# A change to a kernel

A Trainium2 kernel in raw Bass. Each change is traced through the code before it is run; then its result is given, and at the end why.

## The inputs

From the reference program:

~~~python
kernel_name = 'mk_vit_tower_postln_d1_tok_img1024_r4_734a75'
~~~

The reference program's inputs, by name, type and shape:

~~~text
x: float32 [32, 3, 96, 96]
L0_tok_W: float32 [256, 768]
L0_tok_b: float32 [256]
L0_tok_cls_token: float32 [1, 1, 256]
L0_tok_pos_embedding: float32 [1, 37, 256]
L0_attn_Wp: float32 [256, 40]
L0_attn_bp: float32 [40]
L0_attn_Wv: float32 [256, 256]
L0_attn_Wo: float32 [256, 256]
L0_ffn_ln_gamma: float32 [256]
L0_ffn_ln_beta: float32 [256]
L0_ffn_fc1_q: int32 [256, 1024]
L0_ffn_fc1_scales: float32 [2, 1024]
L0_ffn_fc1_bias: float32 [1024]
L0_ffn_fc2_q: int32 [1024, 256]
L0_ffn_fc2_scales: float32 [8, 256]
L0_ffn_fc2_bias: float32 [256]
~~~

## The kernel

This version passes the check below. Parts that the changes do not touch are left out, as marked.

~~~python
from contextlib import ExitStack
import concourse.bass as bass
from concourse import mybir
ALU = mybir.AluOpType
ACT = mybir.ActivationFunctionType
F32 = mybir.dt.float32
BF16 = mybir.dt.bfloat16
I32 = mybir.dt.int32
EPS = 1e-5
MASKED = -1e4
ZERO_POINT = 128.0
def vit_block(nc, x, tok_W, tok_b, cls_token, pos, Wp, bp, Wv, Wo, ln_gamma, ln_beta,
              fc1_q, fc1_scales, fc1_bias, fc2_q, fc2_scales, fc2_bias, out):
    B, C, IMG, _ = x.shape
    D, PATCH_DIM = tok_W.shape
    T = pos.shape[1]
    NP = T - 1
    PATCH = 16
    GRID = IMG // PATCH
    KT = PATCH_DIM // 128
    E2 = D // 128
    HALF = B // 2
    HR = HALF * GRID
    HD = Wp.shape[1]
    H = 8
    DEPTH = HD // H
    DH = D // H
    NTOK = B * T
    IT = 3
    R = IT * T
    TILES = -(-B // IT)
    CI = 8
    CHUNKS = B // CI
    CP, CT = CI * NP, CI * T
    F = fc1_q.shape[1]
    FB = F // 128
    FQ = FB // 2
    G1, G2 = fc1_scales.shape[0], fc2_scales.shape[0]
    BR = HD // 4
    UROWS = HD * T
    PARTS = 3
    HALF_AT = 64
    def images(t):
        return min(IT, B - t * IT) if isinstance(t, int) else IT
    def rows(t):
        return images(t) * T
# ... lines 47 to 50 left out
    with ExitStack() as ctx:
        def sb(name, shape, dt=F32):
            return ctx.enter_context(nc.sbuf_tensor(name, shape, dt))
        def ps(name, shape):
            return ctx.enter_context(nc.psum_tensor(name, shape, F32))
        def sem(name):
            return ctx.enter_context(nc.semaphore(name))
        bank_bc = ps("bank_bc", [128, 2, 512])
        bank_cd = ps("bank_cd", [128, 2, 512])
        bank_ctx, bank_turn = bank_cd[:, 0, :], bank_cd[:, 1, :]
        bank_y = ps("bank_y", [128, 512])
        bank_z = ps("bank_z", [128, 512])
        bank_v = ps("bank_v", [128, 512])
        bank_o = ps("bank_o", [128, 512])
        ident = sb("ident", [128, 128])
        x_rows_all = sb("x_rows", [128, 2 * C * PATCH * IMG])
        x_rows = x_rows_all[0:HR, :].rearrange("p (n k) -> p n k", n=2 * C)
        xT = sb("xT", [128, KT, B * NP])
        w_rows = sb("w_rows", [128, E2, PATCH_DIM])
        wT = sb("wT", [128, KT, D])
        pos_rows = sb("pos_rows", [T, D])
# ... lines 72 to 75 left out
        posb = sb("posb", [128, E2, T])
        hT = sb("hT", [128, E2, NTOK])
        hT_proj = sb("hT_proj", [128, E2, R])
        hT_res = sb("hT_res", [128, E2, R])
        wvp = sb("wvp", [128, E2, D + HD])
        wp_dh = sb("wp_dh", [128, E2, HD])
        bp_half = sb("bp_half", [HD, 1])
        bp_row = sb("bp_row", [1, HD])
        bp_row_dh = sb("bp_row_dh", [1, HD])
        ones_row = sb("ones_row", [1, 128])
        path_f = sb("path_f", [HD, CT])
        path_rest = sb("path_rest", [HD, CT])
# ... lines 88 to 93 stand in the diff
        own_image = sb("own_image", [128, IT])
        horner = sb("horner", [128, 2, H * T])
        sim = sb("sim", [128, H, T])
        probs = sb("probs", [128, H, IT, T])
        v_ones = sb("v_ones", [128, H, DH + 1])
        recip = sb("recip", [128, H])
        ctx_rows = sb("ctx_rows", [128, D])
        ctxT = sb("ctxT", [128, E2, R])
        wo = sb("wo", [128, E2, D])
# ... lines 103 to 108 left out
        assert TILES * D <= 2 * PATCH * IMG
        patches = sb("patches", [128, 2 * PATCH * IMG])
        x_pat = patches[0:HR, :].rearrange("p (n g k) -> p n g k", n=2, g=GRID)
        h2 = patches[:, 0:TILES * D].rearrange("p (t d) -> p t d", t=TILES)
        n2 = sb("n2", [128, D])
        hnT = sb("hnT", [128, E2, NTOK])
        q1 = sb("q1", [128, G1, F], I32)
        q2 = sb("q2", [128, G2, D], I32)
        s1 = sb("s1", [128, G1, F])
        s2 = sb("s2", [128, G2, D])
# ... lines 119 to 131 stand in the diff
        fvar = sb("fvar", [128, 1])
        frstd = sb("frstd", [128, 1])
        fin = sb("fin", [128, D])
        path_dram = nc.dram_tensor("path_dram", (2, PARTS, HALF, HD, T), BF16, kind="Internal").ap()
        w_in = sem("w_in")
        x_in = [sem(f"x_in{i}") for i in range(2 * C)]
        par_in = sem("par_in")
        mats_in = sem("mats_in")
        q_in = sem("q_in")
        bias_in = sem("bias_in")
        consts = sem("consts")
        bias_step = sem("bias_step")
        colwise = sem("colwise")
        wT_psum = sem("wT_psum")
        wT_ready = sem("wT_ready")
# ... lines 147 to 149 left out
        xT_psum = sem("xT_psum")
        xT_dve = sem("xT_dve")
        xT_act = sem("xT_act")
        tok_psum = sem("tok_psum")
        hT_ready = sem("hT_ready")
        cls_ready = sem("cls_ready")
        path_psum = sem("path_psum")
        path_f_ready = sem("path_f_ready")
# ... lines 158 to 163 stand in the diff
        hT_proj_in = sem("hT_proj_in")
        hT_res_in = sem("hT_res_in")
        proj_done = sem("proj_done")
# ... lines 167 to 195 left out
        res_ready = sem("res_ready")
        fmv_ready = sem("fmv_ready")
        frstd_step = sem("frstd_step")
# ... lines 199 to 205 stand in the diff
        def image_rows(ap, n):
            return ap.rearrange("p (b t) -> p b t", t=n)
        def spread(ap, n):
            return ap.rearrange("p (o t) -> p o t", o=1).broadcast_to([ap.shape[0], n, ap.shape[1]])
        block = ctx.enter_context(nc.Block())
        @block.sync
        def _(sp):
            sp.dma_start(w_rows[:], tok_W.rearrange("(e p) k -> p e k", p=128)).then_inc(w_in, 16)
            for half in range(2):
                for c in range(C):
                    n = half * C + c
                    src = x[half * HALF:(half + 1) * HALF, c].rearrange("b (g i) w -> b g (i w)", i=PATCH)
                    sp.dma_start(x_rows[:, n, :], src).then_inc(x_in[n], 16)
            sp.dma_start(wvp[:, :, 0:D], Wv.rearrange("(e p) n -> p e n", p=128)).then_inc(mats_in, 16)
            sp.dma_start(wo[:], Wo.rearrange("(e p) n -> p e n", p=128)).then_inc(mats_in, 16)
            sp.wait_ge(bias_step, 1)
            for part in range(PARTS):
# ... lines 223 to 237 stand in the diff
                             path_dram[half].rearrange("n b r t -> (n b) (r t)")).then_inc(q_parts_in, 16)
            def load_proj(t):
                if counts(t):
                    sp.wait_ge(proj_done, t)
                sp.dma_start(hT_proj[:, :, 0:rows(t)],
                             hT[:, :, bass.ds(t * R, rows(t))]).then_inc(hT_proj_in, 16)
            def load_res(t):
                if counts(t):
                    sp.wait_ge(wo_done, t)
                sp.dma_start(hT_res[:, :, 0:rows(t)],
                             hT[:, :, bass.ds(t * R, rows(t))]).then_inc(hT_res_in, 16)
            def store(t):
                n = rows(t)
                sp.wait_ge(fin_ready, t + 1)
                sp.dma_start(out_flat[bass.ds(t * R, n), :], fin[0:n, :]).then_inc(stored, 16)
            def slot(t):
                if there(t + 2):
                    load_proj(t + 2)
                if there(t):
                    load_res(t)
                if there(t - 4):
                    store(t - 4)
            sp.wait_ge(hT_ready, E2)
# ... lines 261 to 283 stand in the diff
                slot(t)
            sp.wait_ge(stored, 16 * TILES)
        @block.gpsimd
        def _(pool):
            def const(ins):
                ins.then_inc(consts, 1)
            const(pool.memset(ident[:], 1.0))
# ... lines 291 to 322 stand in the diff
            bias_step_done(pool.memset(ones_bf[:], 1.0))
            bias_step_done(pool.memset(half_bf[:], 0.5))
            def bias_split():
                pool.wait_ge(bias_in, 2 * PARTS * 16)
                bias_step_done(pool.tensor_copy(bias_parts[:], bias_f))
                pool.wait_ge(bias_step, 4)
                bias_step_done(pool.tensor_tensor(bias_rest, bias_f, bias_parts[:], ALU.subtract))
                pool.wait_ge(bias_step, 5)
                bias_step_done(pool.tensor_copy(bias_mid[:], bias_rest))
                pool.wait_ge(bias_step, 6)
                bias_step_done(pool.tensor_copy(bias_parts[32:64], bias_mid[32:64]))
                pool.wait_ge(bias_step, 7)
                bias_step_done(pool.tensor_tensor(bias_parts[64:96], bias_rest[64:96], bias_mid[64:96], ALU.subtract))
                pool.wait_ge(bias_step, 8)
            def last_agreement(t):
                n = rows(t)
                pool.wait_ge(uB_done, t + 1)
                pool.tensor_tensor(agree[0:n, 4 * H:5 * H, :], agree[0:n, 4 * H:5 * H, :],
                                   spread(causal[0:n, :], H), ALU.add).then_inc(g0_done, 1)
            def norms(t):
                n = rows(t)
                pool.wait_ge(mv_ready, t + 1)
                steps = ((small[0:n, 0:1], mv[0:n, 1:2], eps_col[0:n], ALU.add),
                         (rstd[0:n, 0:1], small[0:n, 0:1], minus_half[0:n], ALU.pow),
                         (small[0:n, 1:2], rstd[0:n, 0:1], rstd[0:n, 0:1], ALU.mult),
                         (small[0:n, 2:3], small[0:n, 1:2], mv[0:n, 1:2], ALU.mult),
                         (small[0:n, 3:4], small[0:n, 2:3], eps_col[0:n], ALU.add))
                for i, (dst, a, b, op) in enumerate(steps):
# ... lines 351 to 353 left out
            def final_norm(t):
                n = rows(t)
                pool.wait_ge(fmv_ready, t + 1)
                pool.tensor_tensor(fvar[0:n], fmv[0:n, 1:2], eps_col[0:n], ALU.add).then_inc(frstd_step, 1)
                pool.wait_ge(frstd_step, t + 1)
                pool.tensor_tensor(frstd[0:n], fvar[0:n], minus_half[0:n], ALU.pow).then_inc(frstd_ready, 1)
            def slot(t):
                if there(t):
                    last_agreement(t)
                if there(t - 2):
                    norms(t - 2)
                if there(t - 4):
                    final_norm(t - 4)
            bias_split()
            for t in range(LOOP.start):
                slot(t)
            with pool.Fori(LOOP.start, LOOP.stop) as t:
                slot(t)
            for t in range(LOOP.stop, TILES + 4):
                slot(t)
        @block.tensor
        def _(pe):
            mm = pe.matmul
            pe.wait_ge(consts, 2)
            pe.wait_ge(w_in, 16)
            for j, bank in enumerate((bank_y, bank_z, bank_v)):
                for k in (2 * j, 2 * j + 1):
                    for e in range(E2):
# ... lines 382 to 410 stand in the diff
                n = rows(t)
                pe.wait_ge(hT_proj_in, 16 * (t + 1))
                if counts(t):
                    pe.wait_ge(v_ready, t)
                    pe.wait_ge(path_k_ready, t)
# ... lines 416 to 431 stand in the diff
                n = rows(t)
                pe.wait_ge(probs_ready, t + 1)
                pe.wait_ge(v_ready, t + 1)
                if counts(t):
                    pe.wait_ge(ctx_ready, t)
                for h in range(H):
                    last = mm(bank_ctx[0:n, h * (DH + 1):(h + 1) * (DH + 1)],
                              probs[0:n, h, 0:images(t), :].rearrange("p b q -> p (b q)"), v_ones[0:n, h, :],
                              start=True, stop=True)
                last.then_inc(pv_done, 1)
            def turn_ctx(t):
                n = rows(t)
# ... lines 444 to 448 left out
                for e in range(E2):
                    last = pe.transpose(bank_turn[:, e * R:e * R + n], ctx_rows[0:n, e * 128:(e + 1) * 128],
                                        ident[0:n, 0:n])
                last.then_inc(ctxT_psum, 1)
            def output_product(t):
                n = rows(t)
                pe.wait_ge(ctxT_ready, t + 1)
# ... lines 456 to 463 stand in the diff
                mm(bank_o[0:n, 128:D], hT_res[:, 1, 0:n], ident[:], start=False, stop=True).then_inc(wo_done, 1)
            def turn_normed(t):
                n = rows(t)
# ... lines 467 to 471 left out
                for e in range(E2):
                    last = pe.transpose(bank_turn[:, (E2 + e) * R:(E2 + e) * R + n], n2[0:n, e * 128:(e + 1) * 128],
                                        ident[0:n, 0:n])
                last.then_inc(n2T_psum, 1)
            def hidden(t, q):
                n = rows(t)
# ... lines 478 to 481 left out
                for i in range(FQ):
                    f = q * FQ + i
                    for e in range(E2):
                        mm(bank_y[:, i * R:i * R + n], w1[:, e, f * 128:(f + 1) * 128],
                           hnT[:, e, bass.ds(t * R, n)], start=(e == 0), stop=False)
                    last = mm(bank_y[:, i * R:i * R + n], bias_parts[:, f * 128:(f + 1) * 128], ones_bf[:, 0:n],
                              start=False, stop=True)
                last.then_inc(y_psum, 1)
            def feed_forward_output(t):
                n = rows(t)
                if counts(t):
                    pe.wait_ge(res_ready, t)
                for f in range(FB):
                    if f % FQ == 0:
# ... lines 496 to 510 stand in the diff
                    turn_normed(t - 2)
                if there(t + 1):
                    values_and_paths(t + 1)
# ... lines 514 to 559 stand in the diff
            for t in range(LOOP.stop, TILES + 3):
                slot(t)
        @block.scalar
        def _(act):
# ... lines 564 to 568 left out
                (vec_rows[3 * E2:4 * E2], ln_beta.rearrange("(e p) -> e p", p=128)),
                (bp_row[:], bp.rearrange("(o n) -> o n", o=1)),
                (wp_dh[:], Wp.rearrange("(e p) n -> p e n", p=128)),
# ... lines 572 to 577 stand in the diff
                dst = xT[:, 2 * c + 1, half * HR * GRID:(half + 1) * HR * GRID].rearrange("p (r a g) -> p a g r", a=2, g=3)
                src = bank_cd[:, :, 0:3 * HR].rearrange("p a (g r) -> p a g r", g=3)
                act.activation(dst, src, ACT.Copy).then_inc(xT_act, 1)
            def paths(c):
# ... lines 582 to 588 stand in the diff
                act.activation(path_parts[:, c % 2, 0, :], path_f[:], ACT.Copy, scale=0.5).then_inc(path_hi_ready, 1)
            def own_paths(t):
                n = rows(t)
                act.wait_ge(proj_done, t + 1)
                if counts(t):
                    act.wait_ge(uB_done, t)
                act.activation(path_k[0:n, :], bank_v[0:n, D:D + HD], ACT.Tanh, scale=0.5).then_inc(path_k_ready, 1)
            def agreements(t):
                n = rows(t)
                act.wait_ge(uA_done, t + 1)
                act.activation(agree[0:n, H:2 * BR, :], agree[0:n, H:2 * BR, :], ACT.Copy, bias=0.5).then_inc(gA_done, 1)
                act.wait_ge(uB_done, t + 1)
                act.activation(agree[0:n, 2 * BR:4 * H, :], agree[0:n, 2 * BR:4 * H, :], ACT.Copy,
                               bias=0.5).then_inc(gB_done, 1)
            def values(t):
                n = rows(t)
# ... lines 605 to 607 left out
                act.activation(v_ones[0:n, :, 0:DH], bank_v[0:n, 0:D].rearrange("p (h d) -> p h d", h=H),
                               ACT.Copy).then_inc(v_ready, 1)
            def exponentials(t):
                n = rows(t)
# ... lines 612 to 614 left out
                for b in range(images(t)):
                    last = act.activation(probs[0:n, :, b, :], sim[0:n], ACT.Exp, scale=1.0 / DEPTH,
                                          bias=own_image[0:n, b:b + 1])
                last.then_inc(probs_ready, 1)
            def ctx_columns(t):
                n = rows(t)
# ... lines 621 to 624 left out
                act.activation(ctxT[:, :, 0:n], bank_turn[:, 0:E2 * R].rearrange("p (e r) -> p e r", e=E2)[:, :, 0:n],
                               ACT.Copy).then_inc(ctxT_ready, 1)
            def normed_columns(t):
                n = rows(t)
                act.wait_ge(n2T_psum, t + 1)
                for e in range(E2):
                    last = act.activation(hnT[:, e, bass.ds(t * R, n)], bank_turn[:, (E2 + e) * R:(E2 + e) * R + n], ACT.Identity,
                                          scale=gamma_col[:, e:e + 1], bias=beta_col[:, e:e + 1])
                last.then_inc(hnT_ready, 1)
            def half_tanh(t, q):
                n = rows(t)
# ... lines 636 to 644 stand in the diff
                    values(t)
                    exponentials(t)
                if there(t - 3):
                    half_tanh(t - 3, 1)
                if there(t - 1):
                    ctx_columns(t - 1)
                if there(t - 2):
# ... lines 652 to 675 stand in the diff
            for t in range(LOOP.stop, TILES + 3):
                slot(t)
# ... lines 678 to 686 stand in the diff
                    dve.wait_ge(xT_psum, 2 * n - 2)
                dve.tensor_copy(x_pat[:, n % 2].rearrange("p g (i j) -> p g i j", i=PATCH),
                                x_rows[:, n, :].rearrange("p (i g j) -> p g i j", i=PATCH, g=GRID)).then_inc(x_pat_ready, 1)
            def x_columns(n):
                dve.wait_ge(xT_psum, 2 * n + 1)
                half, c = divmod(n, C)
# ... lines 693 to 703 stand in the diff
                    dve.wait_ge(split_step, 3 * c)
                stt(out=path_rest[:], in0=path_f[:], scalar=0.5, in1=path_parts[:, c % 2, 0, :], op0=ALU.mult,
                    op1=ALU.subtract).then_inc(split_step, 1)
                dve.wait_ge(split_step, 3 * c + 1)
                dve.tensor_copy(path_parts[:, c % 2, 1, :], path_rest[:]).then_inc(split_step, 1)
                dve.wait_ge(split_step, 3 * c + 2)
                tt(path_parts[:, c % 2, 2, :], path_rest[:], path_parts[:, c % 2, 1, :], ALU.subtract).then_inc(split_step, 1)
            def products(t, second):
                n = rows(t)
                if second:
# ... lines 714 to 717 left out
                r = slice(second * 2 * BR, (second + 1) * 2 * BR)
                tt(agree[0:n, r, :].rearrange("p (k r) q -> p k r q", k=2),
                   bank_bc[0:n, :, 0:BR * T].rearrange("p k (r q) -> p k r q", q=T),
                   path_k[0:n, r].rearrange("p (k r o) -> p k r o", k=2, o=1).broadcast_to([n, 2, BR, T]),
                   ALU.mult).then_inc(uB_done if second else uA_done, 1)
            def similarities(t):
                n = rows(t)
                def depth(j):
                    return agree[0:n, j * H:(j + 1) * H, :].rearrange("p h q -> p (h q)")
                def part(i):
                    return horner[0:n, i, :]
                dve.wait_ge(gA_done, t + 1)
                stt(out=part(0), in0=depth(0), scalar=1.5, in1=depth(1), op0=ALU.add, op1=ALU.mult).then_inc(horner_step, 1)
                dve.wait_ge(gB_done, t + 1)
                dve.wait_ge(horner_step, 3 * t + 1)
                stt(out=part(1), in0=part(0), scalar=1.0, in1=depth(2), op0=ALU.add, op1=ALU.mult).then_inc(horner_step, 1)
                dve.wait_ge(horner_step, 3 * t + 2)
                stt(out=part(0), in0=part(1), scalar=1.0, in1=depth(3), op0=ALU.add, op1=ALU.mult).then_inc(horner_step, 1)
# ... lines 736 to 739 left out
                stt(out=sim[0:n].rearrange("p h q -> p (h q)"), in0=part(0), scalar=1.0, in1=depth(4), op0=ALU.add,
                    op1=ALU.mult).then_inc(sim_ready, 1)
            def normalise_ctx(t):
# ... lines 743 to 749 left out
                tt(ctx_rows[0:n, :].rearrange("p (h d) -> p h d", h=H), weighted[:, :, 0:DH],
                   recip[0:n, :].rearrange("p (h o) -> p h o", o=1).broadcast_to([n, H, DH]), ALU.mult).then_inc(ctx_ready, 1)
# ... lines 752 to 757 left out
            def normalise(t):
                n = rows(t)
                dve.wait_ge(rstd_ready, t + 1)
                row = h2[0:n, bass.ds(t, 1), :].rearrange("p o d -> p (o d)")
                ts(row, bank_o[0:n, 0:D], mv[0:n, 0:1], rstd[0:n, 0:1], ALU.subtract, ALU.mult).then_inc(h2_ready, 1)
# ... lines 763 to 765 left out
                ts(n2[0:n, :], row, rstd[0:n, 1:2], None, ALU.mult).then_inc(n2_ready, 1)
            def silu(t, q):
                n = rows(t)
# ... lines 769 to 771 left out
                stt(out=act2[:, q * FQ:(q + 1) * FQ, 0:n], in0=th[:, q, :, 0:n], scalar=1.0,
                    in1=bank_y[:, 0:FQ * R].rearrange("p (f n) -> p f n", f=FQ)[:, :, 0:n], op0=ALU.add,
                    op1=ALU.mult).then_inc(act_ready, 1)
            def residual(t):
                n = rows(t)
# ... lines 777 to 779 left out
                row = h2[0:n, bass.ds(t, 1), :].rearrange("p o d -> p (o d)")
                stt(out=res[0:n, :], in0=row, scalar=2.0, in1=bank_z[0:n, 0:D], op0=ALU.mult,
                    op1=ALU.add).then_inc(res_ready, 1)
# ... lines 783 to 786 left out
            def final(t):
                n = rows(t)
                dve.wait_ge(frstd_ready, t + 1)
# ... lines 790 to 796 stand in the diff
                    measure(t - 2)
                if there(t):
                    similarities(t)
                if there(t - 3):
                    silu(t - 3, 0)
                if there(t - 1):
# ... lines 803 to 808 stand in the diff
                    silu(t - 3, 1)
                if there(t - 4):
                    final(t - 4)
                if there(t + 1):
                    products(t + 1, 0)
            by_patch(0)
            by_patch(1)
            x_columns(0)
            by_patch(2)
            x_columns(1)
            dve.wait_ge(par_in, 16 * N_PAR)
            for j in range(DEPTH):
                d = DEPTH - 1 - j
                dve.tensor_copy(bp_row_dh[:, j * H:(j + 1) * H], bp_row[:].rearrange("o (h d) -> o h d", d=DEPTH)[:, :, d])
                last = dve.tensor_copy(wvp[:, :, D + j * H:D + (j + 1) * H],
                                       wp_dh[:].rearrange("p e (h d) -> p e h d", d=DEPTH)[:, :, :, d])
            last.then_inc(colwise, 1)
            dve.wait_ge(pos_psum, 2)
            dve.tensor_copy(vec_cols[:], bank_o[:, E2 * T:E2 * T + N_VEC]).then_inc(colwise, 1)
            ts(bp_half[:], bank_o[0:HD, E2 * T + N_VEC:E2 * T + N_VEC + 1], 0.5, None, ALU.mult).then_inc(colwise, 1)
            dve.wait_ge(colwise, 2)
            for e in range(E2):
                ts(posb[:, e, 1:T], bank_o[:, e * T + 1:(e + 1) * T], tokb_col[:, e:e + 1], None, ALU.add)
                tt(posb[:, e, 0:1], bank_o[:, e * T:e * T + 1], cls_col[:, e:e + 1], ALU.add).then_inc(posb_step, 1)
            x_columns(2)
            dve.wait_ge(posb_step, E2)
# ... lines 835 to 863 stand in the diff
                slot(t)
_INS = ["x", "L0_tok_W", "L0_tok_b", "L0_tok_cls_token", "L0_tok_pos_embedding", "L0_attn_Wp", "L0_attn_bp",
        "L0_attn_Wv", "L0_attn_Wo", "L0_ffn_ln_gamma", "L0_ffn_ln_beta", "L0_ffn_fc1_q", "L0_ffn_fc1_scales",
        "L0_ffn_fc1_bias", "L0_ffn_fc2_q", "L0_ffn_fc2_scales", "L0_ffn_fc2_bias"]
def kernel(**inputs):
# ... lines 869 to 873 left out
    for name in _INS:
        a = np.ascontiguousarray(inputs[name])
        arrays[f"in_{name}"] = a
        args.append(nc.dram_tensor(f"in_{name}", a.shape, mybir.dt.from_np(a.dtype), kind="ExternalInput").ap())
    B = inputs["x"].shape[0]
    _, T, D = inputs["L0_tok_pos_embedding"].shape
    args.append(nc.dram_tensor("out_0", (B, T, D), F32, kind="ExternalOutput").ap())
# ... lines 881 to 883 left out
~~~

## The check

Each version is built for the chip and then run in the instruction-level simulator with its race detector on. The run must end, and the outputs must be finite and agree with the reference within bounds. A version can fail by a data race, a semaphore race, a deadlock, NaN or inf, wrong values, a read of memory that it has not written, or a refusal by the build. The simulator fills memory that was never written with NaN and refuses most reads of bytes that still belong to an earlier tile.

## Change 1, to the kernel above

~~~diff
--- before.py
+++ after.py
@@ -88,6 +88,9 @@
         path_parts = sb("path_parts", [HD, 2, PARTS, CT], BF16)
         q_parts = sb("q_parts", [128, UROWS], BF16)
         pick = sb("pick", [128, NTOK], BF16)
+        FIRST = CI // IT
+        q_first = sb("q_first", [PARTS * CI, UROWS], BF16)
+        pick_first = sb("pick_first", [PARTS * CI, FIRST * R], BF16)
         path_k = sb("path_k", [128, HD])
         agree = sb("agree", [128, HD, T])
         causal = sb("causal", [128, T])
@@ -119,13 +122,13 @@
         w1 = sb("w1", [128, G1, F])
         w2 = sb("w2", [128, G2, D])
         BIAS = 32 * PARTS
-        bias_f, bias_rest = (w.rearrange("p g n -> p (g n)")[0:BIAS, 0:F + D] for w in (w1, w2))
+        bias_f, bias_rest = (w.rearrange("p a b -> p (a b)")[0:BIAS, 0:F + D] for w in (agree, hnT))
         bias_mid = sb("bias_mid", [BIAS, F + D], BF16)
         bias_parts = sb("bias_parts", [BIAS, F + D], BF16)
         ones_bf = sb("ones_bf", [BIAS, 128], BF16)
         half_bf = sb("half_bf", [BIAS, 128], BF16)
-        th = sb("th", [128, 2, FQ, R])
-        act2 = sb("act2", [128, FB, R])
+        th = x_rows_all[:, 0:FB * R].rearrange("p (q f n) -> p q f n", q=2, f=FQ)
+        act2 = x_rows_all[:, FB * R:2 * FB * R].rearrange("p (f n) -> p f n", f=FB)
         res = sb("res", [128, D])
         fstats = sb("fstats", [128, 6])
         fmv = sb("fmv", [128, 2])
@@ -158,6 +161,7 @@
         path_hi_ready = sem("path_hi_ready")
         split_step = sem("split_step")
         path_out = sem("path_out")
+        q_first_in = sem("q_first_in")
         q_parts_in = sem("q_parts_in")
         s2_ready = sem("s2_ready")
         dequant = sem("dequant")
@@ -199,7 +203,7 @@
         frstd_ready = sem("frstd_ready")
         fin_ready = sem("fin_ready")
         stored = sem("stored")
-        N_CONST = 21
+        N_CONST = 25
         N_PAR, N_MATS, N_Q = 7, 2, 4
         LOOP = range(4, TILES - 2)
         out_flat = out.rearrange("b t d -> (b t) d")
@@ -223,15 +227,18 @@
                 p = 32 * part
                 sp.dma_start(bias_f[p:p + 1, 0:F], fc1_bias.rearrange("(o n) -> o n", o=1)).then_inc(bias_in, 16)
                 sp.dma_start(bias_f[p:p + 1, F:F + D], fc2_bias.rearrange("(o n) -> o n", o=1)).then_inc(bias_in, 16)
-            def paths_out(c):
+            sp.dma_start(q1[:], fc1_q.rearrange("(g p) n -> p g n", p=128)).then_inc(q_in, 16)
+            sp.dma_start(s1[:], fc1_scales.rearrange("(o g) n -> o g n", o=1).broadcast_to([128, G1, F])).then_inc(q_in, 16)
+            sp.dma_start(q2[:], fc2_q.rearrange("(g p) n -> p g n", p=128)).then_inc(q_in, 16)
+            sp.dma_start(s2[:], fc2_scales.rearrange("(o g) n -> o g n", o=1).broadcast_to([128, G2, D])).then_inc(q_in, 16)
+            def path_part_out(c, part):
                 half, first = divmod(c * CI, HALF)
-                for part in range(PARTS):
-                    if part == 0:
-                        sp.wait_ge(path_hi_ready, c + 1)
-                    else:
-                        sp.wait_ge(split_step, 3 * c + part + 1)
-                    sp.dma_start(path_dram[half, part, first:first + CI].rearrange("b r t -> r b t"),
-                                 image_rows(path_parts[:, c % 2, part, :], T)).then_inc(path_out, 16)
+                if part == 0:
+                    sp.wait_ge(path_hi_ready, c + 1)
+                else:
+                    sp.wait_ge(split_step, 3 * c + part + 1)
+                sp.dma_start(path_dram[half, part, first:first + CI].rearrange("b r t -> r b t"),
+                             image_rows(path_parts[:, c % 2, part, :], T)).then_inc(path_out, 16)
             def paths_in(half):
                 sp.wait_ge(path_out, 16 * PARTS * (half + 1) * CHUNKS // 2)
                 sp.dma_start(q_parts[half * HALF_AT:half * HALF_AT + PARTS * HALF, :],
@@ -261,23 +268,28 @@
             sp.wait_ge(cls_ready, E2)
             load_proj(0)
             load_res(0)
+            for part in range(PARTS):
+                path_part_out(0, part)
+            for part in range(PARTS):
+                sp.wait_ge(path_out, 16 * (part + 1) if part < PARTS - 1 else 16 * PARTS)
+                sp.dma_start(q_first[part * CI:(part + 1) * CI, :],
+                             path_dram[0, part, 0:CI].rearrange("b r t -> b (r t)")).then_inc(q_first_in, 16)
             sp.wait_ge(consts, N_CONST)
-            paths_out(0)
-            paths_out(1)
+            for part in range(PARTS):
+                path_part_out(1, part)
             paths_in(0)
             load_proj(1)
-            sp.dma_start(q1[:], fc1_q.rearrange("(g p) n -> p g n", p=128)).then_inc(q_in, 16)
-            sp.dma_start(s1[:], fc1_scales.rearrange("(o g) n -> o g n", o=1).broadcast_to([128, G1, F])).then_inc(q_in, 16)
-            sp.dma_start(q2[:], fc2_q.rearrange("(g p) n -> p g n", p=128)).then_inc(q_in, 16)
-            sp.dma_start(s2[:], fc2_scales.rearrange("(o g) n -> o g n", o=1).broadcast_to([128, G2, D])).then_inc(q_in, 16)
-            paths_out(2)
             sp.wait_ge(hT_ready, E2 * CHUNKS // 2)
             load_proj(2)
-            paths_out(3)
+            for part in range(PARTS):
+                path_part_out(2, part)
+            slot(1)
+            slot(2)
+            for part in range(PARTS):
+                path_part_out(3, part)
             paths_in(1)
             sp.wait_ge(hT_ready, E2 * CHUNKS)
-            for t in range(1, LOOP.start):
-                slot(t)
+            slot(3)
             with sp.Fori(LOOP.start, LOOP.stop - 1) as t:
                 slot(t)
             for t in range(LOOP.stop - 1, TILES + 4):
@@ -291,32 +303,39 @@
             pool.wait_ge(consts, 1)
             const(pool.affine_select(out=ident[:], in_=ident[:], compare_op=ALU.is_equal, fill=0.0, base=0,
                                      pattern=[[-1, 128]], channel_multiplier=1))
+            const(pool.memset(pick_first[:], 0.0))
+            pool.wait_ge(consts, 3)
+            for part in range(PARTS):
+                some = image_rows(pick_first[:], T)
+                const(pool.affine_select(out=some, in_=some, compare_op=ALU.not_equal, fill=1.0,
+                                         base=part * CI, pattern=[[1, FIRST * IT], [0, T]], channel_multiplier=-1))
+                pool.wait_ge(consts, 4 + part)
             const(pool.memset(q_parts[:], 0.0))
             const(pool.memset(pick[:], 0.0))
-            pool.wait_ge(consts, 4)
+            pool.wait_ge(consts, 8)
             for part in range(PARTS):
                 for half in range(2):
                     some = image_rows(pick[half * HALF_AT:(half + 1) * HALF_AT, half * HALF * T:(half + 1) * HALF * T], T)
                     const(pool.affine_select(out=some, in_=some, compare_op=ALU.not_equal, fill=1.0,
                                              base=part * HALF, pattern=[[1, HALF], [0, T]], channel_multiplier=-1))
-                pool.wait_ge(consts, 6 + 2 * part)
+                pool.wait_ge(consts, 10 + 2 * part)
             const(pool.memset(minus_half[:], -0.5))
             const(pool.memset(eps_col[:], EPS))
             const(pool.memset(ones_row[:], 1.0))
             const(pool.memset(v_ones[:], 1.0))
             const(pool.memset(own_image[:], 0.0))
-            pool.wait_ge(consts, 15)
+            pool.wait_ge(consts, 19)
             const(pool.affine_select(out=own_image[:], in_=own_image[:], compare_op=ALU.is_ge, fill=MASKED, base=0,
                                      pattern=[[-T, IT]], channel_multiplier=1))
-            pool.wait_ge(consts, 16)
+            pool.wait_ge(consts, 20)
             const(pool.affine_select(out=own_image[:], in_=own_image[:], compare_op=ALU.is_ge, fill=MASKED,
                                      base=T - 1, pattern=[[T, IT]], channel_multiplier=-1))
             const(pool.memset(causal[:], 0.5))
-            pool.wait_ge(consts, 18)
+            pool.wait_ge(consts, 22)
             for b in reversed(range(IT)):
                 const(pool.affine_select(out=causal[0:T * (b + 1)], in_=causal[0:T * (b + 1)], compare_op=ALU.is_ge,
                                          fill=MASKED, base=T * b, pattern=[[1, T]], channel_multiplier=-1))
-                pool.wait_ge(consts, 18 + IT - b)
+                pool.wait_ge(consts, 22 + IT - b)
             def bias_step_done(ins):
                 ins.then_inc(bias_step, 1)
             bias_step_done(pool.memset(bias_f, 0.0))
@@ -382,29 +401,30 @@
                         at = (k % 2) * D + e * 128
                         last = pe.transpose(bank[:, at:at + 128], w_rows[:, e, k * 128:(k + 1) * 128], ident[:])
                 last.then_inc(wT_psum, 1)
-            def turn_block(n):
+            def turn_block(n, ih):
+                banks = (bank_bc, bank_cd)[ih]
                 pe.wait_ge(x_pat_ready, n + 1)
-                for ih, banks in enumerate((bank_bc, bank_cd)):
-                    if n > 0:
-                        pe.wait_ge(xT_act if ih else xT_dve, n)
-                    for g in range(GRID):
-                        last = pe.transpose(banks[:, g // 3, (g % 3) * HR:(g % 3 + 1) * HR],
-                                            x_pat[:, n % 2, g, ih * 128:(ih + 1) * 128], ident[0:HR, 0:HR])
-                    last.then_inc(xT_psum, 1)
-            def project(c):
-                for e, bank in enumerate((bank_y, bank_z)):
-                    if c > 0:
-                        pe.wait_ge(hT_ready, E2 * (c - 1) + e + 1)
-                    for k in range(KT):
-                        last = mm(bank[:, 0:CP], wT[:, k, e * 128:(e + 1) * 128], xT[:, k, c * CP:(c + 1) * CP],
-                                  start=(k == 0), stop=(k == KT - 1))
+                if n > 0:
+                    pe.wait_ge(xT_act if ih else xT_dve, n)
+                for g in range(GRID):
+                    last = pe.transpose(banks[:, g // 3, (g % 3) * HR:(g % 3 + 1) * HR],
+                                        x_pat[:, n % 2, g, ih * 128:(ih + 1) * 128], ident[0:HR, 0:HR])
+                last.then_inc(xT_psum, 1)
+            def project(c, e, blocks=range(KT)):
+                bank = (bank_y, bank_z)[e]
+                if c > 0:
+                    pe.wait_ge(hT_ready, E2 * (c - 1) + e + 1)
+                    if e == 0:
+                        pe.wait_ge(path_f_ready, c)
+                for k in blocks:
+                    last = mm(bank[:, 0:CP], wT[:, k, e * 128:(e + 1) * 128], xT[:, k, c * CP:(c + 1) * CP],
+                              start=(k == 0), stop=(k == KT - 1))
+                if KT - 1 in blocks:
                     last.then_inc(tok_psum, 1)
             def project_paths(c):
                 pe.wait_ge(hT_ready, E2 * (c + 1))
-                if c > 0:
-                    pe.wait_ge(path_f_ready, c)
                 for e in range(E2):
-                    last = mm(bank_o[0:HD, 0:CT], wvp[:, e, D:D + HD], hT[:, e, c * CT:(c + 1) * CT],
+                    last = mm(bank_y[0:HD, 0:CT], wvp[:, e, D:D + HD], hT[:, e, c * CT:(c + 1) * CT],
                               start=(e == 0), stop=(e == E2 - 1))
                 last.then_inc(path_psum, 1)
             def values_and_paths(t):
@@ -416,16 +436,20 @@
                 mm(bank_v[0:n, 0:D + HD], hT_proj[:, 0, 0:n], wvp[:, 0, :], start=True, stop=False)
                 mm(bank_v[0:n, 0:D + HD], hT_proj[:, 1, 0:n], wvp[:, 1, :], start=False, stop=False)
                 mm(bank_v[0:n, D:D + HD], ones_row[:, 0:n], bp_row_dh[:], start=False, stop=True).then_inc(proj_done, 1)
-            def broadcast_paths(t, second, first_half=False):
-                n = rows(t)
-                k = PARTS * HALF if first_half else HALF_AT + PARTS * HALF
+            def broadcast_paths(t, second):
+                n = rows(t)
+                if isinstance(t, int) and t < FIRST:
+                    chosen, parts = pick_first[:, t * R:(t + 1) * R], q_first[:]
+                else:
+                    k = PARTS * HALF if isinstance(t, int) and (t + 1) * IT <= HALF else HALF_AT + PARTS * HALF
+                    chosen, parts = pick[0:k, bass.ds(t * R, n)], q_parts[0:k, :]
                 if second:
                     pe.wait_ge(uA_done, t + 1)
                 elif counts(t):
                     pe.wait_ge(uB_done, t)
                 for j in range(2):
                     at = (2 * second + j) * BR * T
-                    last = mm(bank_bc[0:n, j, 0:BR * T], pick[0:k, bass.ds(t * R, n)], q_parts[0:k, at:at + BR * T],
+                    last = mm(bank_bc[0:n, j, 0:BR * T], chosen, parts[:, at:at + BR * T],
                               start=True, stop=True)
                 last.then_inc(bcB_done if second else bcA_done, 1)
             def weigh(t):
@@ -456,8 +480,6 @@
                 pe.wait_ge(hT_res_in, 16 * (t + 1))
                 if counts(t):
                     pe.wait_ge(h2_ready, t)
-                else:
-                    pe.wait_ge(path_f_ready, CHUNKS)
                 mm(bank_o[0:n, 0:D], ctxT[:, 0, 0:n], wo[:, 0, :], start=True, stop=False)
                 mm(bank_o[0:n, 0:D], ctxT[:, 1, 0:n], wo[:, 1, :], start=False, stop=False)
                 mm(bank_o[0:n, 0:128], hT_res[:, 0, 0:n], ident[:], start=False, stop=False)
@@ -496,15 +518,19 @@
                         pe.wait_ge(act_ready, 2 * t + f // FQ + 1)
                     mm(bank_z[0:n, 0:D], act2[:, f, 0:n], w2[:, f, :], start=(f == 0), stop=False)
                 mm(bank_z[0:n, 0:D], half_bf[:, 0:n], bias_parts[:, F:F + D], start=False, stop=True).then_inc(z_psum, 1)
-            def slot(t, first_half=False):
+            def slot(t, start=None, middle=None):
                 if there(t):
-                    broadcast_paths(t, 1, first_half)
+                    broadcast_paths(t, 1)
+                if start:
+                    start()
                 if there(t - 3):
                     hidden(t - 3, 0)
                 if there(t - 1):
                     weigh(t - 1)
                 if there(t - 3):
                     hidden(t - 3, 1)
+                if middle:
+                    middle()
                 if there(t - 1):
                     turn_ctx(t - 1)
                 if there(t - 2):
@@ -514,46 +540,57 @@
                 if there(t - 3):
                     feed_forward_output(t - 3)
                 if there(t + 1):
-                    broadcast_paths(t + 1, 0, first_half)
+                    broadcast_paths(t + 1, 0)
                 if there(t - 1):
                     output_product(t - 1)
-            turn_block(0)
-            turn_block(1)
+            for n in range(2):
+                for ih in range(2):
+                    turn_block(n, ih)
+            pe.wait_ge(wT_ready, 3)
+            pe.wait_ge(xT_dve, 2)
+            pe.wait_ge(xT_act, 2)
+            project(0, 0, range(4))
             pe.wait_ge(par_in, 16 * N_PAR)
             for e in range(E2):
                 pe.transpose(bank_o[:, e * T:(e + 1) * T], pos_rows[:, e * 128:(e + 1) * 128], ident[0:T, 0:T])
             pe.transpose(bank_o[:, E2 * T:E2 * T + N_VEC], vec_rows[:], ident[0:N_VEC, 0:N_VEC]).then_inc(pos_psum, 1)
             pe.wait_ge(colwise, 1)
             pe.transpose(bank_o[0:HD, E2 * T + N_VEC:E2 * T + N_VEC + 1], bp_row_dh[:], ident[0:1, 0:1]).then_inc(pos_psum, 1)
-            turn_block(2)
-            pe.wait_ge(wT_ready, 3)
+            turn_block(2, 0)
+            turn_block(2, 1)
             pe.wait_ge(xT_dve, C)
             pe.wait_ge(xT_act, C)
-            project(0)
-            project(1)
+            project(0, 0, range(4, KT))
+            project(0, 1)
+            turn_block(3, 0)
+            turn_block(3, 1)
             pe.wait_ge(cls_ready, E2)
             pe.wait_ge(colwise, 3)
             project_paths(0)
-            turn_block(3)
+            turn_block(4, 0)
+            turn_block(4, 1)
+            project(1, 0)
+            project(1, 1)
+            turn_block(5, 0)
+            turn_block(5, 1)
             project_paths(1)
-            turn_block(4)
-            turn_block(5)
             pe.wait_ge(mats_in, 16 * N_MATS)
             pe.wait_ge(consts, N_CONST)
             pe.wait_ge(xT_dve, 2 * C)
+            pe.wait_ge(xT_act, 2 * C)
+            pe.wait_ge(q_first_in, 16 * PARTS)
+            slot(-1)
+            project(2, 0)
+            slot(0)
+            project(2, 1)
             pe.wait_ge(q_parts_in, 16)
-            slot(-1, first_half=True)
-            pe.wait_ge(xT_act, 2 * C)
-            project(2)
-            slot(0, first_half=True)
-            project_paths(2)
-            project(3)
+            slot(1, start=lambda: project_paths(2), middle=lambda: project(3, 0))
+            slot(2, middle=lambda: project(3, 1))
             project_paths(3)
-            slot(1, first_half=True)
-            slot(2, first_half=True)
             pe.wait_ge(dequant, 2)
             pe.wait_ge(bias_step, 8)
-            slot(3, first_half=True)
+            pe.wait_ge(path_f_ready, CHUNKS)
+            slot(3)
             pe.wait_ge(q_parts_in, 32)
             with pe.Fori(LOOP.start, LOOP.stop) as t:
                 slot(t)
@@ -572,6 +609,10 @@
             ):
                 act.dma_start(dst, src).then_inc(par_in, 16)
             act.preload_act_table(ACT.Exp)
+            for j, bank in enumerate((bank_y, bank_z, bank_v)):
+                act.wait_ge(wT_psum, j + 1)
+                act.activation(wT[:, 2 * j:2 * j + 2, :], bank[:].rearrange("p (k d) -> p k d", k=2),
+                               ACT.Copy).then_inc(wT_ready, 1)
             def x_columns(n):
                 act.wait_ge(xT_psum, 2 * n + 2)
                 half, c = divmod(n, C)
@@ -582,7 +623,7 @@
                 act.wait_ge(path_psum, c + 1)
                 if c > 0:
                     act.wait_ge(split_step, 3 * c - 2)
-                act.activation(path_f[:], bank_o[0:HD, 0:CT], ACT.Tanh, scale=0.5, bias=bp_half[:]).then_inc(path_f_ready, 1)
+                act.activation(path_f[:], bank_y[0:HD, 0:CT], ACT.Tanh, scale=0.5, bias=bp_half[:]).then_inc(path_f_ready, 1)
                 act.wait_ge(path_f_ready, c + 1)
                 if c >= 2:
                     act.wait_ge(path_out, 16 * PARTS * (c - 1))
@@ -636,9 +677,11 @@
                 act.wait_ge(y_psum, 2 * t + q + 1)
                 act.activation(th[:, q, :, 0:n], bank_y[:, 0:FQ * R].rearrange("p (f n) -> p f n", f=FQ)[:, :, 0:n],
                                ACT.Tanh, scale=0.5).then_inc(th_ready, 1)
-            def slot(t):
+            def slot(t, start=None):
                 if there(t):
                     agreements(t)
+                if start:
+                    start()
                 if there(t - 3):
                     half_tanh(t - 3, 0)
                 if there(t):
@@ -652,24 +695,21 @@
                     normed_columns(t - 2)
                 if there(t + 1):
                     own_paths(t + 1)
-            x_columns(0)
-            x_columns(1)
-            x_columns(2)
+            for n in range(4):
+                x_columns(n)
             act.wait_ge(colwise, 3)
             paths(0)
-            x_columns(3)
-            paths(1)
             x_columns(4)
             x_columns(5)
+            paths(1)
+            act.wait_ge(q_in, 16 * N_Q)
+            act.activation(s2[:], s2[:], ACT.Copy, scale=0.25).then_inc(s2_ready, 1)
             act.wait_ge(consts, N_CONST)
             slot(-1)
             slot(0)
-            paths(2)
+            slot(1, start=lambda: paths(2))
+            slot(2)
             paths(3)
-            slot(1)
-            act.wait_ge(q_in, 16 * N_Q)
-            act.activation(s2[:], s2[:], ACT.Copy, scale=0.25).then_inc(s2_ready, 1)
-            slot(2)
             slot(3)
             with act.Fori(LOOP.start, LOOP.stop) as t:
                 slot(t)
@@ -678,9 +718,6 @@
         @block.vector
         def _(dve):
             tt, ts, stt = dve.tensor_tensor, dve.tensor_scalar, dve.scalar_tensor_tensor
-            for j, bank in enumerate((bank_y, bank_z, bank_v)):
-                dve.wait_ge(wT_psum, j + 1)
-                dve.tensor_copy(wT[:, 2 * j:2 * j + 2, :], bank[:].rearrange("p (k d) -> p k d", k=2)).then_inc(wT_ready, 1)
             def by_patch(n):
                 dve.wait_ge(x_in[n], 16)
                 if n >= 2:
@@ -693,11 +730,10 @@
                 dst = xT[:, 2 * c, half * HR * GRID:(half + 1) * HR * GRID].rearrange("p (r a g) -> p a g r", a=2, g=3)
                 src = bank_bc[:, :, 0:3 * HR].rearrange("p a (g r) -> p a g r", g=3)
                 dve.tensor_copy(dst, src).then_inc(xT_dve, 1)
-            def tokens(c):
-                for e, bank in enumerate((bank_y, bank_z)):
-                    dve.wait_ge(tok_psum, E2 * c + e + 1)
-                    tt(image_rows(hT[:, e, c * CT:(c + 1) * CT], T)[:, :, 1:T], image_rows(bank[:, 0:CP], NP),
-                       spread(posb[:, e, 1:T], CI), ALU.add).then_inc(hT_ready, 1)
+            def tokens(c, e):
+                dve.wait_ge(tok_psum, E2 * c + e + 1)
+                tt(image_rows(hT[:, e, c * CT:(c + 1) * CT], T)[:, :, 1:T], image_rows((bank_y, bank_z)[e][:, 0:CP], NP),
+                   spread(posb[:, e, 1:T], CI), ALU.add).then_inc(hT_ready, 1)
             def split_paths(c):
                 dve.wait_ge(path_hi_ready, c + 1)
                 if c > 0:
@@ -790,7 +826,7 @@
                 if counts(t):
                     dve.wait_ge(stored, 16 * t)
                 ts(fin[0:n, :], res[0:n, :], fmv[0:n, 0:1], frstd[0:n, 0:1], ALU.subtract, ALU.mult).then_inc(fin_ready, 1)
-            def slot(t):
+            def slot(t, middle=None):
                 if there(t):
                     products(t, 1)
                 if there(t - 2):
@@ -803,6 +839,8 @@
                     normalise_ctx(t - 1)
                 if there(t - 2):
                     normalise(t - 2)
+                if middle:
+                    middle()
                 if there(t - 4):
                     residual(t - 4)
                 if there(t - 3):
@@ -835,29 +873,32 @@
             for e in range(E2):
                 dve.tensor_copy(image_rows(hT[:, e, :], T)[:, :, 0], posb[:, e, 0:1].broadcast_to([128, B])).then_inc(cls_ready, 1)
             by_patch(3)
-            tokens(0)
+            tokens(0, 0)
             by_patch(4)
-            tokens(1)
-            split_paths(0)
+            tokens(0, 1)
             x_columns(3)
             by_patch(5)
+            split_paths(0)
+            x_columns(4)
+            dve.wait_ge(q_in, 16 * N_Q)
+            stt(out=w1[:], in0=q1[:], scalar=-ZERO_POINT, in1=s1[:], op0=ALU.add, op1=ALU.mult).then_inc(dequant, 1)
+            tokens(1, 0)
+            tokens(1, 1)
+            x_columns(5)
             split_paths(1)
-            x_columns(4)
-            x_columns(5)
+            dve.wait_ge(bias_step, 8)
             slot(-1)
-            tokens(2)
-            slot(0)
-            split_paths(2)
-            tokens(3)
-            split_paths(3)
-            slot(1)
-            dve.wait_ge(q_in, 16 * N_Q)
-            dve.wait_ge(bias_step, 8)
-            stt(out=w1[:], in0=q1[:], scalar=-ZERO_POINT, in1=s1[:], op0=ALU.add, op1=ALU.mult).then_inc(dequant, 1)
-            slot(2)
             dve.wait_ge(s2_ready, 1)
             stt(out=w2[:], in0=q2[:], scalar=-ZERO_POINT, in1=s2[:], op0=ALU.add, op1=ALU.mult).then_inc(dequant, 1)
-            slot(3)
+            tokens(2, 0)
+            slot(0)
+            tokens(2, 1)
+            def split_and_tokens():
+                split_paths(2)
+                tokens(3, 0)
+            slot(1, middle=split_and_tokens)
+            slot(2, middle=lambda: tokens(3, 1))
+            slot(3, middle=lambda: split_paths(3))
             with dve.Fori(LOOP.start, LOOP.stop) as t:
                 slot(t)
             for t in range(LOOP.stop, TILES + 4):
~~~

### Trace

1. Hunks in order.
- Buffers: `q_first` and `pick_first` (24 partitions) are new. `bias_f`/`bias_rest` move from w1/w2 to `agree`/`hnT`, and `th`/`act2` become views of `x_rows_all`.
- Semaphores: `q_first_in` is new, and `N_CONST` goes from 21 to 25.
- sync: the q loads move early, `paths_out` becomes `path_part_out(c, part)`, `q_first` is loaded back from `path_dram`, and slots 1 to 3 are interleaved with the path stores.
- gpsimd: `pick_first` is built and later `consts` counts rise by 4.
- tensor: `turn_block` and `project` are split, path products go to bank_y, and tiles below FIRST use `q_first`.
- scalar: it takes over the wT copies, and `paths` moves.
- vector: the wT copies leave, tokens are split by `e`, and dequantisation moves early.

2. Sizes. `a=2, g=3` with two 128-row halves per patch row fits GRID=6, IMG=96, NP=36, T=37, R=111. The four chunks used give B=32, HALF=16, TILES=11. FIRST=8//3=2, CT=296, CP=288, HD=40, D=256, E2=2. FQ·R≤512 fits FQ=4, FB=8, F=1024.
- `agree` has 40·37=1480 columns for F+D=1280. `hnT` has 2368.
- `x_rows_all` has 9216 columns for 2·8·111=1776.
- Each view fits.

3. `consts`. ident brings 2, the `pick_first` memset 3, and its selects 4, 5, 6 (waits `4 + part`). The q_parts and pick memsets bring 7 and 8 (wait 8). The pick selects reach 14, five memsets 19, own_image 21, causal 22, and three selects 25. All waits match, and `N_CONST = 25` closes it.

`pick_first` is 1 where partition = part·8 + image, for images 0..5. `q_first[part * CI:(part + 1) * CI, :]` uses the same row order. Tiles 0 and 1 use columns 0..221. The matmul has K=24 in BF16 on both sides, starting at partition 0. That is legal.

4. Can `agree` be overwritten while it still holds biases? `dve.wait_ge(bias_step, 8)` stands before DVE's `slot(-1)`, whose `products(0, 0)` is the first write of `agree`. Pool's counts run 1 (bias_f memset), 3 (ones, half), then 4 to 8. The last read of `hnT` as `bias_rest` makes the eighth count. ACT's first `hnT` write needs `n2T_psum`, which lies downstream of that DVE wait. Closed.

`th` and `act2` overlay x_rows blocks 0 and 1, read by `by_patch(0)` and `by_patch(1)`. Their first writes are in slot 3, after the whole DVE chain. Closed.

5. Is bank_y safe for split groups? `pe.wait_ge(wT_ready, 3)` puts ACT's reads of banks y, z and v before `project(0, 0, range(4))`. Blocks 0..3 need x_columns 0 and 1 on both engines, hence the waits for 2. Between the two parts PE writes only bank_o, bank_bc and bank_cd, so the group's bits in bank_y survive; k=4,5 continue with start false.

`project_paths(0)` follows `hT_ready` 2. `project(1, 0)` waits `path_f_ready` 1, so ACT has read the path product. `project_paths(1)` waits `hT_ready` 4. Before hidden(0), `pe.wait_ge(path_f_ready, CHUNKS)` stands ahead of slot 3. Closed.

6. Is there a wait cycle in the prologue?
- by_patch(4) needs xT_psum 6, from blocks 0 to 2; by_patch(5) needs 8, from block 3, ahead of project_paths(0).
- ACT's x_columns(3) precedes paths(0) and needs count 8, which PE gives before project_paths(0).
- paths(1) follows x_columns(5), which needs 12, given before project_paths(1).
- DVE's split_paths(0) precedes x_columns(4); it needs only paths(0).

No cycle there.

Slots: PE slot(1) calls project_paths(2) as its `start`, needing hT_ready 6 from `tokens(2, 1)`, ahead of DVE slot(1). Its middle project(3,0) needs path_f_ready 3 from ACT's `start`, after agreements(1), which needs broadcast(1,1), issued first. sync gives load_proj(2) before path_part_out(2), and slots 1 and 2 give tiles 3 and 4 before path_part_out(3). paths_in(1) needs split_paths(3), in the middle of DVE slot(3), which needs only loads already issued. No cycle.

7. The path store and its reload. On sync, chunk 0 runs:
`for part in range(PARTS): path_part_out(0, part)`, each DMA ending `.then_inc(path_out, 16)`. The next loop then has
`sp.wait_ge(path_out, 16 * (part + 1) if part < PARTS - 1 else 16 * PARTS)`, followed by a read of `path_dram[0, part, 0:CI]`.

All three stores are issued before the first wait. The part 0 wait asks for 16, while up to 48 can be arriving from three DMAs. Does anything else wait for store 0 before store 1 starts? Store 1 waits only `split_step` 2 and store 2 only `split_step` 3; both come from DVE, which read SBUF and know nothing of the store. No `path_out` wait lies between the stores.

Does the queue order their completions? The Trainium skill's DMA page says completion is not FIFO per issuing engine, and that when two DMAs in flight share a semaphore, a partial count can be filled by the later DMA's engine completions. Store 0 spreads over several engines, and some of stores 1 and 2's increments can fill its 16. So 16 does not identify store 0, and 32 does not identify stores 0 and 1. Only the third wait, 48, is a total. The reloads of parts 0 and 1 are therefore unordered with the DRAM writes they read.

8. Do the other uses of the same semaphore share the pattern? `paths_in(0)` waits 96 with exactly 96 issued, and `paths_in(1)` waits 192 with exactly 192. ACT's paths(2) waits 48, when 96 may have been issued. However, agreements(1) ahead of it needs uB_done 2, thus PE's broadcast(1,1), issued after `pe.wait_ge(q_parts_in, 16)`, which lies behind sync's wait for 96. So 48 is already established there. ACT's paths(3) waits 96 and is established likewise. `q_in` is waited only at its full 64, and `q_first_in` at its full 48. Only the new loop's waits for 16 and 32 are partial.

9. Remaining places. `w1` and `w2` no longer hold biases, so early dequantisation conflicts with nothing printed. `s2_ready` comes from ACT before its consts wait. q_parts rows 48..63 are covered by the memset, ordered by `sp.wait_ge(consts, N_CONST)` before `paths_in(0)`. broadcast(4,0) uses k=48, since 15≤16. Nothing further fails.

10. Weighing. Counts, aliases, banks and the wait graph hold. The one fault is in step 7: the waits for 16 and 32 on `path_out` stand with three DMAs on that semaphore, so different increments can meet them. It depends on no unusual schedule, since the code orders none of these stores. The DRAM read-after-write race is its consequence; the ambiguous wait comes first. The forecast is a semaphore race. The doubt left is whether the detector treats stores on one queue as completing in order.

Verdict before the run: it fails with a semaphore race (chance of passing: 13 in 100).

### Result

The version failed with a semaphore race.

~~~text
SemaphoreRace: SP (I-83) waits for semaphore $129 path_out >= 16, which can be met by SP (I-77) (incremented it to 16) and also by SP (I-81) (incremented it to 48): on hardware the wait may pass after either.
~~~

## Trying a fix

Step 7 found this. I-83 is the part 0 reload's wait for 16; I-77 and I-81 are chunk 0's first and third stores, reaching 16 and 48. The reloads need the full 48. `paths_in` waits for everything issued so far, and the counts that ACT's `paths` waits for are already established (step 8), so nothing else needs mending.

~~~diff
--- before.py
+++ after.py
@@ -271,6 +271,6 @@
             for part in range(PARTS):
                 path_part_out(0, part)
+            sp.wait_ge(path_out, 16 * PARTS)
             for part in range(PARTS):
-                sp.wait_ge(path_out, 16 * (part + 1) if part < PARTS - 1 else 16 * PARTS)
                 sp.dma_start(q_first[part * CI:(part + 1) * CI, :],
                              path_dram[0, part, 0:CI].rearrange("b r t -> b (r t)")).then_inc(q_first_in, 16)
~~~

Exactly three stores precede the wait for 48, so it counts all their increments, and every reload follows every write it reads. Chunk 1's stores are issued after it and cannot fill the count; ACT's wait for 48 is safe for the same reason. `split_step` 3 was already awaited, so no cycle arises. Space and counts stay unchanged. The remaining risk is a second fault that the early stop hid, in the reordered slots or aliased buffers. Chance of passing: 91 in 100.

The patched version passed the check.

The passing run confirms that one wait for `16 * PARTS` ahead of the reloads removes the ambiguous wait, and no second fault showed in the simulator; the patched version was not run on a chip. The patch cures the fault. It gives up letting the reloads of parts 0 and 1 start before store 2 has landed; keeping that with all three stores in flight could be done with a semaphore for each part.

## Why change 1 failed

The rule comes from the message and from the Trainium skill's DMA page: completion is not FIFO per issuing engine, and DMAs in flight on one semaphore can fill an early count. Before the change `path_dram` was read only by `paths_in`, whose wait covers every store issued so far. By that page a chip could read stale data in the reload; not run there.

The trace in hindsight. Step 7 decided it, and its order of events holds.

Incomplete, though right about the loads: step 6, "split_paths(3), in the middle of DVE slot(3), which needs only loads already issued". By code order `similarities(3)`, `silu(0, 0)`, `normalise_ctx(2)` and `normalise(1)` come before that middle, so it also needs PE and ACT work of slot 3; the absence of a cycle does not follow from loads alone. The patched version keeps that order and ran to its end, which settles deadlock in the simulator.

Steps 4 and 5 lean partly on left-out waits, and step 2 derives its shapes. The doubt about the detector's view of one queue is settled: it does not order these stores.

To carry over. When one store-all-then-wait-once semaphore gains waits for partial counts, check whether several DMAs on it are already in flight; a partial count identifies the stores that landed only if every increment it leaves out is ordered after the wait, or after the increments it counts. Otherwise wait for everything issued so far, or use a separate semaphore.
